# Graph-convolution pass: adjacency loads split into two halves with their own semaphores, and later-layer node stores moved from the sync queue to the scalar queue

A Trainium2 kernel in raw Bass, reviewed for correctness before it was run.

## The reference

~~~python
import numpy as np
import jax
import jax.numpy as jnp
def _softmax(x, axis=-1):
    return jax.nn.softmax(x, axis=axis)
def _gelu(x):
    return jax.nn.gelu(x, approximate=True)
def _silu(x):
    return jax.nn.silu(x)
def _sigmoid(x):
    return jax.nn.sigmoid(x)
def _layernorm(x, axis=-1, eps=1e-05):
    m = jnp.mean(x, axis=axis, keepdims=True)
    v = jnp.var(x, axis=axis, keepdims=True)
    return (x - m) / jnp.sqrt(v + eps)
def _scatter_add(tgt, idx, src, axis=0):
    return tgt.at[idx].add(src)
def _segment_sum(src, seg, n):
    return jax.ops.segment_sum(src, seg, n)
kernel_name = 'mk_gnn_resnorm_d2_gnn_r8_24be26'
def setup_inputs(seed: int=0):
    np.random.seed(seed)
    _w = jnp.asarray
    def _rec_inputs():
        import jax
        import jax.numpy as jnp
        _gk = jax.random.key(seed)
        x = -0.000202 + 1 * jax.random.normal(jax.random.fold_in(_gk, 1), (12500, 64), jnp.float32)
        _s = jax.random.randint(jax.random.fold_in(_gk, 2), (100000,), 0, 12500, jnp.int32)
        _d = jax.random.randint(jax.random.fold_in(_gk, 3), (100000,), 0, 12500, jnp.int32)
        _loop = jnp.arange(12500, dtype=jnp.int32)
        src = jnp.concatenate([_s, _d, _loop])
        dst = jnp.concatenate([_d, _s, _loop])
        _o = jnp.argsort(dst, stable=True)
        src = src[_o]
        dst = dst[_o]
        edge_attr_16 = -5.3897e-05 + 0.999841 * jax.random.normal(jax.random.fold_in(_gk, 11), (212500, 16), jnp.float32)
        return (x, src, dst, edge_attr_16)
    x, src, dst, edge_attr_16 = _rec_inputs()
    def _L0_gnn_setup():
        import jax, jax.numpy as jnp
        import numpy as np
        N, E, D, ED, H, O = (12500, 200000, 64, 16, 64, 64)
        key = jax.random.key(seed)
        ks = jax.random.split(key, 8)
        fan_in = 2 * D + ED
        s = 1.0 / np.sqrt(fan_in)
        return {'x': jax.random.normal(ks[0], (N, D), dtype=jnp.float32), 'edge_attr': jax.random.normal(ks[1], (E, ED), dtype=jnp.float32), 'edge_index': jax.random.randint(ks[2], (2, E), 0, N, dtype=jnp.int32), 'W1': jax.random.normal(ks[3], (fan_in, H), dtype=jnp.float32) * s, 'b1': jnp.zeros((H,), dtype=jnp.float32), 'W2': jax.random.normal(ks[4], (2 * H + ED, H), dtype=jnp.float32) * s, 'b2': jnp.zeros((H,), dtype=jnp.float32), 'W3': jax.random.normal(ks[5], (2 * H + ED, O), dtype=jnp.float32) * s, 'b3': jnp.zeros((O,), dtype=jnp.float32)}
    _L0_gnn_all = _L0_gnn_setup()
    _L0_gnn_in = {k: v for k, v in _L0_gnn_all.items() if k in ('W1', 'b1', 'W2', 'b2', 'W3', 'b3')}
    del _L0_gnn_all
    def _L1_gnn_setup():
        import jax, jax.numpy as jnp
        import numpy as np
        N, E, F, FE, L = (6250, 100000, 64, 16, 2)
        AVG_DEG_LOG = float(np.log(17.0))
        EPS_STD = 1e-05
        EPS_BN = 1e-05
        def _pna_layer(x, src, dst, edge_attr, We, be, Wp, bp, Wo, bo, Wl, bl, g, b):
            n = x.shape[0]
            e = edge_attr @ We.T + be
            m = jnp.concatenate([x[dst], x[src], e], axis=-1) @ Wp.T + bp
            ones = jnp.ones((m.shape[0],), x.dtype)
            cnt = jax.ops.segment_sum(ones, dst, n)
            ssum = jax.ops.segment_sum(m, dst, n)
            denom = jnp.maximum(cnt, 1.0)[:, None]
            mean = ssum / denom
            mean_sq = jax.ops.segment_sum(m * m, dst, n) / denom
            std = jnp.sqrt(jnp.maximum(mean_sq - mean * mean, 0.0) + EPS_STD)
            mn = jax.ops.segment_min(m, dst, n)
            mn = jnp.where(jnp.isfinite(mn), mn, 0.0)
            mx = jax.ops.segment_max(m, dst, n)
            mx = jnp.where(jnp.isfinite(mx), mx, 0.0)
            agg = jnp.concatenate([mean, mn, mx, std, ssum], axis=-1)
            deg = jnp.maximum(cnt, 1.0)[:, None]
            amp = jnp.log(deg + 1.0) / AVG_DEG_LOG
            att = AVG_DEG_LOG / jnp.log(deg + 1.0)
            out = jnp.concatenate([agg, agg * amp, agg * att], axis=-1)
            out = jnp.concatenate([x, out], axis=-1) @ Wo.T + bo
            out = out @ Wl.T + bl
            mu = out.mean(axis=0)
            var = out.var(axis=0)
            out = (out - mu) / jnp.sqrt(var + EPS_BN) * g + b
            return jax.nn.relu(out)
        key = jax.random.key(seed)
        ks = jax.random.split(key, 13)
        s = 0.05
        return {'x': jax.random.normal(ks[0], (N, F), jnp.float32), 'edge_index': jax.random.randint(ks[1], (2, E), 0, N, dtype=jnp.int32), 'edge_attr': jax.random.normal(ks[2], (E, FE), jnp.float32), 'W_edge': s * jax.random.normal(ks[3], (L, F, FE), jnp.float32), 'b_edge': s * jax.random.normal(ks[4], (L, F), jnp.float32), 'W_pre': s * jax.random.normal(ks[5], (L, F, 3 * F), jnp.float32), 'b_pre': s * jax.random.normal(ks[6], (L, F), jnp.float32), 'W_post': s * jax.random.normal(ks[7], (L, F, 16 * F), jnp.float32), 'b_post': s * jax.random.normal(ks[8], (L, F), jnp.float32), 'W_lin': s * jax.random.normal(ks[9], (L, F, F), jnp.float32), 'b_lin': s * jax.random.normal(ks[10], (L, F), jnp.float32), 'bn_gamma': jnp.ones((L, F), jnp.float32), 'bn_beta': jnp.zeros((L, F), jnp.float32)}
    _L1_gnn_all = _L1_gnn_setup()
    _L1_gnn_in = {k: v for k, v in _L1_gnn_all.items() if k in ('W_edge', 'b_edge', 'W_pre', 'b_pre', 'W_post', 'b_post', 'W_lin', 'b_lin', 'bn_gamma', 'bn_beta')}
    del _L1_gnn_all
    return {'x': x, 'src': src, 'dst': dst, 'edge_attr_16': edge_attr_16, 'L0_gnn_W1': _L0_gnn_in['W1'], 'L0_gnn_b1': _L0_gnn_in['b1'], 'L0_gnn_W2': _L0_gnn_in['W2'], 'L0_gnn_b2': _L0_gnn_in['b2'], 'L0_gnn_W3': _L0_gnn_in['W3'], 'L0_gnn_b3': _L0_gnn_in['b3'], 'L1_gnn_W_edge': _L1_gnn_in['W_edge'], 'L1_gnn_b_edge': _L1_gnn_in['b_edge'], 'L1_gnn_W_pre': _L1_gnn_in['W_pre'], 'L1_gnn_b_pre': _L1_gnn_in['b_pre'], 'L1_gnn_W_post': _L1_gnn_in['W_post'], 'L1_gnn_b_post': _L1_gnn_in['b_post'], 'L1_gnn_W_lin': _L1_gnn_in['W_lin'], 'L1_gnn_b_lin': _L1_gnn_in['b_lin'], 'L1_gnn_bn_gamma': _L1_gnn_in['bn_gamma'], 'L1_gnn_bn_beta': _L1_gnn_in['bn_beta']}
def reference(x, src, dst, edge_attr_16, L0_gnn_W1, L0_gnn_b1, L0_gnn_W2, L0_gnn_b2, L0_gnn_W3, L0_gnn_b3, L1_gnn_W_edge, L1_gnn_b_edge, L1_gnn_W_pre, L1_gnn_b_pre, L1_gnn_W_post, L1_gnn_b_post, L1_gnn_W_lin, L1_gnn_b_lin, L1_gnn_bn_gamma, L1_gnn_bn_beta):
    import jax
    import jax.numpy as jnp
    def _L0_gnn_ref(x, edge_attr, edge_index, W1, b1, W2, b2, W3, b3):
        import jax, jax.numpy as jnp
        import numpy as np
        N, E, D, ED, H, O = (12500, 200000, 64, 16, 64, 64)
        src = edge_index[0]
        dst = edge_index[1]
        n_nodes = x.shape[0]
        def conv(h, W, b):
            m = jnp.concatenate([h[dst], h[src], edge_attr], axis=1) @ W + b
            return jax.ops.segment_sum(m, dst, num_segments=n_nodes)
        h = jax.nn.relu(conv(x, W1, b1))
        h = jax.nn.relu(conv(h, W2, b2))
        return conv(h, W3, b3)
    def _L1_gnn_ref(x, edge_index, edge_attr, W_edge, b_edge, W_pre, b_pre, W_post, b_post, W_lin, b_lin, bn_gamma, bn_beta):
        import jax, jax.numpy as jnp
        import numpy as np
        N, E, F, FE, L = (6250, 100000, 64, 16, 2)
        AVG_DEG_LOG = float(np.log(17.0))
        EPS_STD = 1e-05
        EPS_BN = 1e-05
        def _pna_layer(x, src, dst, edge_attr, We, be, Wp, bp, Wo, bo, Wl, bl, g, b):
            n = x.shape[0]
            e = edge_attr @ We.T + be
            m = jnp.concatenate([x[dst], x[src], e], axis=-1) @ Wp.T + bp
            ones = jnp.ones((m.shape[0],), x.dtype)
            cnt = jax.ops.segment_sum(ones, dst, n)
            ssum = jax.ops.segment_sum(m, dst, n)
            denom = jnp.maximum(cnt, 1.0)[:, None]
            mean = ssum / denom
            mean_sq = jax.ops.segment_sum(m * m, dst, n) / denom
            std = jnp.sqrt(jnp.maximum(mean_sq - mean * mean, 0.0) + EPS_STD)
            mn = jax.ops.segment_min(m, dst, n)
            mn = jnp.where(jnp.isfinite(mn), mn, 0.0)
            mx = jax.ops.segment_max(m, dst, n)
            mx = jnp.where(jnp.isfinite(mx), mx, 0.0)
            agg = jnp.concatenate([mean, mn, mx, std, ssum], axis=-1)
            deg = jnp.maximum(cnt, 1.0)[:, None]
            amp = jnp.log(deg + 1.0) / AVG_DEG_LOG
            att = AVG_DEG_LOG / jnp.log(deg + 1.0)
            out = jnp.concatenate([agg, agg * amp, agg * att], axis=-1)
            out = jnp.concatenate([x, out], axis=-1) @ Wo.T + bo
            out = out @ Wl.T + bl
            mu = out.mean(axis=0)
            var = out.var(axis=0)
            out = (out - mu) / jnp.sqrt(var + EPS_BN) * g + b
            return jax.nn.relu(out)
        src, dst = (edge_index[0], edge_index[1])
        for l in range(L):
            x = _pna_layer(x, src, dst, edge_attr, W_edge[l], b_edge[l], W_pre[l], b_pre[l], W_post[l], b_post[l], W_lin[l], b_lin[l], bn_gamma[l], bn_beta[l])
        return x
    edge_index = jnp.stack([src, dst])
    x = _layernorm(x + _L0_gnn_ref(x, edge_attr_16, edge_index, L0_gnn_W1, L0_gnn_b1, L0_gnn_W2, L0_gnn_b2, L0_gnn_W3, L0_gnn_b3), axis=-1)
    x = _layernorm(x + _L1_gnn_ref(x, edge_index, edge_attr_16, L1_gnn_W_edge, L1_gnn_b_edge, L1_gnn_W_pre, L1_gnn_b_pre, L1_gnn_W_post, L1_gnn_b_post, L1_gnn_W_lin, L1_gnn_b_lin, L1_gnn_bn_gamma, L1_gnn_bn_beta), axis=-1)
    return x
_drawn_inputs = setup_inputs
def setup_inputs(seed=0):
    import zlib
    import numpy as np
    out = dict(_drawn_inputs(seed))
    spreads = {'L0_gnn_b1': (0.0, 0.1),
     'L0_gnn_b2': (0.0, 0.537),
     'L0_gnn_b3': (0.0, 0.8),
     'L1_gnn_bn_gamma': (1.0, 0.2),
     'L1_gnn_bn_beta': (0.0, 0.1)}
    factors = {'L1_gnn_b_edge': 4.025, 'L1_gnn_b_post': 8.0, 'L1_gnn_b_lin': 8.0}
    for name, (base, spread) in spreads.items():
        noise = np.random.default_rng([zlib.crc32(name.encode()), seed]).standard_normal(out[name].shape)
        drawn = base * np.exp(spread * noise) if base else spread * noise
        out[name] = jnp.asarray(drawn.astype(out[name].dtype))
    for name, factor in factors.items():
        out[name] = (out[name] * factor).astype(out[name].dtype)
    return out
~~~

## The kernel before

This version passed the check below.

Parts that the change does not touch are left out, as marked.

~~~python
from contextlib import ExitStack
import numpy as np
import concourse.bass as bass
from concourse import mybir
F32 = mybir.dt.float32
I32 = mybir.dt.int32
I16 = mybir.dt.int16
BF16 = mybir.dt.bfloat16
F16 = mybir.dt.float16
ALU = mybir.AluOpType
ACT = mybir.ActivationFunctionType
AX_X = mybir.AxisListType.X
N, E, D, FE = 12500, 212500, 64, 16
P = 128
G = 8
GE = G * P
SLOTS = 4
NG = -(-E // (GE * SLOTS)) * SLOTS
EP = NG * GE
CH = 512
NCH = -(-N // CH)
NP = NCH * CH
assert N + P <= NP
B = CH // P
BLOCKS = -(-N // P)
QUAD = 4
QUADS = NP // P // QUAD
QUAD_BASE = 32
assert QUADS < QUAD_BASE
HB = QUADS * QUAD
TURNS = NG // SLOTS
KC = D + 3 * FE + 1
GC = 11
KINDS = "EPEP"
TURN = len(KINDS)
POS_P = [p for p in range(TURN) if KINDS[p] == "P"]
POS_E = [p for p in range(TURN) if KINDS[p] == "E"]
OF_E = slice(POS_E[0], None, 2)
OF_P = slice(POS_P[0], None, 2)
NQ = len(POS_E)
KT = 38
NGC = TURN * KT
NE = NQ * KT
GEC = GC * P
COLS = NGC * GC
SRC_COLS = COLS + TURN * GC
EA_COLS = COLS + 2 * GC
assert COLS * P >= E and COLS * P >= EP
WIN = 11
HI_A = 46
HI_B = BLOCKS - 2 * HI_A
SUB_B = 6
WX = 4
PARTS = 3 * D
RESET = -float(2.0 ** 127)
EPS_LN = 1e-5
EPS_STD = 1e-5
EPS_BN = 1e-5
AVG_LOG = float(np.log(17.0))
LAYERS = 2
def gate(eng):
    eng.nop(nofuse=True)
class Chip:
# ... lines 64 to 66 left out
    def scope(self, ctx):
# ... lines 68 to 70 left out
        sb = lambda name, shape, dt=F32: ctx.enter_context(nc.sbuf_tensor(name + tag, shape, dt))
        ps = lambda name, shape, dt=F32: ctx.enter_context(nc.psum_tensor(name + tag, shape, dt))
        sems = []
        def sem(name):
            sems.append(nc.alloc_semaphore(name + tag))
# ... lines 76 to 176 left out
def prepare(chip, x_pad, src_cols, dst_pad, dst_cols, heads, col_ends, col_heads, firsts, slot_heads, flags, parts,
            kept, weights):
    nc = chip.nc
    LINE = EP // P
    PIECE = 20
    PIECES = HB // PIECE
    with ExitStack() as ctx:
# ... lines 184 to 256 left out
        def _(sp):
# ... lines 258 to 281 left out
            for rows_of_it, tile in ((kept.ends, pna_ends), (kept.regs, pna_regs)):
                sp.dma_start(rows_of_it, tile[:, :, :]).then_inc(s_kept, 16)
            sp.dma_start(kept.quads, pna_quads[:, :]).then_inc(s_kept, 16)
            count = 48
            for layer, w in enumerate(ws):
                sp.wait_ge(steps[layer].s_done, 1)
                sp.wait_ge(steps[layer].s_one, 2)
                for rows_of_it, tile in zip(kept.weights[layer], w.tiles):
                    sp.dma_start(rows_of_it, tile.ap()).then_inc(s_kept, 16)
                    count += 16
            sp.wait_ge(s_kept, count)
            sp.wait_ge(s_flags, 16)
            sp.wait_ge(s_parts, 16 * PIECES)
# ... lines 295 to 496 left out
def repeats(eng, regs, row, entry, body, most):
    read = lambda r, low, high: eng.value_load(regs[0:1, r, bass.ds(entry, 1)], min_val=low, max_val=high)
    turns = read(row, 1, most)
    with eng.If(turns > 1):
        before = read(row + 1, 0, NGC * most)
        with eng.Fori(1, turns) as n:
            body(n, eng.snap((before + n).with_bounds(min_val=1, max_val=NGC * most)))
def quads_of(eng, table, k):
    both = eng.value_load(table[0:1, bass.ds(k + 1, 1)], min_val=0, max_val=(QUAD_BASE + 1) * QUADS)
    low = eng.snap((both & (QUAD_BASE - 1)).with_bounds(min_val=0, max_val=QUADS))
    return low, eng.snap((both >> 5).with_bounds(min_val=0, max_val=QUADS))
def finished_quads(eng, bounds, body, ready=None):
    low, high = bounds
    with eng.If(high > low):
# ... lines 511 to 514 left out
class DegreeSteps:
# ... lines 516 to 523 left out
    def scalar(self, nc, act):
# ... lines 525 to 531 left out
        for n in range(1, 5):
            act.dma_start(self.view(n), d[:, n, :]).then_inc(self.s_out, 16)
        act.wait_ge(self.s_out, 64)
    def vector(self, v):
        d = self.d
# ... lines 537 to 544 left out
        v.tensor_scalar(d[:, 4, :], d[:, 6, :], 1.0 / AVG_LOG, None, ALU.mult).then_inc(self.s_rows, 1)
        v.wait_ge(self.s_max, 3)
        v.tensor_scalar(d[:, 3, :], d[:, 7, :], AVG_LOG, None, ALU.mult).then_inc(self.s_rows, 1)
def conv_pass(chip, layer, table, src_cols, ea_cols, W, bias, out_rows, counted, degree_rows=None):
    nc = chip.nc
    acc, hs, adj = chip.acc, chip.hs, chip.adj
    first, last = layer == 0, layer == LAYERS
    hots = list(range(TURN)) if first else POS_P
    H = len(hots)
    nth = {pos: n for n, pos in enumerate(hots)}
    M = KC if first else D
    WINDOWS, BASE = (0 if first else 2), 4
    EM = NQ * GC
    SPLIT = 2 * HI_A * WIN
    BANK = HI_A * WIN
    EA = 3 * FE + 1
    WIDE = PARTS + EA + 1 if first else PARTS
    with ExitStack() as ctx:
        sb, ps, sem = chip.scope(ctx)
        idx = sb("idx", [P, len(POS_P), GC], I32)
        data = sb("data", [P, len(POS_P), GC, WIDE], BF16)
        rare_idx = sb("rare_idx", [P, GC], I32)
        rare_data = sb("rare_data", [P, GC, WIDE], BF16)
        rare_hot = sb("rare_hot", [P, GC, P], BF16)
        by_place = sb("by_place", [P, WIDE])
        hot = sb("hot", [P, 2, GC, P], BF16)
        if first:
            low_hot = sb("low_hot", [P, 2, GC, P], F16)
            code = sb("code", [P, 2, GC])
            high_hot = sb("high_hot", [P, 2, BLOCKS * WIN], F16)
        zs = sb("zs", [P, PARTS])
        to_window = sb("to_window", [P, P])
        sums = sb("sums", [KC, QUAD * P])
        h_t = sb("h_t", [D, QUAD * P])
        part_s = sb("part_s", [P, QUAD, D + 1])
        conv = sb("conv", [P, QUAD, D])
        far_low = sb("far_low", [P, P], F16)
        far_high = conv[:, :, :].rearrange("p b f -> p (b f)").bitcast(F16)[:, 0:BLOCKS * WX]
        out = sb("out", [P, 2 * QUAD, D], F32) if last else sb("out", [P, 2 * QUAD, PARTS], BF16)
        wa = sb("wa", [D, D])
        wsum = sb("wsum", [KC, D + 1])
        scratch = sb("scratch", [1, 20])
        far = sb("far", [P, 6, GC])
        near = sb("near", [P, GC])
        far_adj = sb("far_adj", [P, BLOCKS, WX], BF16)
        if first:
            ea = sb("ea", [P, 2, GC, FE])
            rare_ea = sb("rare_ea", [P, GC, FE])
            dense_ea = sb("dense_ea", [P, GC, EA + 1], BF16)
        p_count = ps("p_count", [P, 2, 2, CH])
        p_end = ps("p_end", [P, CH])
        p_z = ps("p_z", [P, CH])
        p_part = ps("p_part", [P, CH])
        p_node = ps("p_node", [P, CH])
        s_idx = [sem(f"s_idx{p}") for p in range(len(POS_P))]
        s_row = [sem(f"s_row{p}") for p in range(len(POS_P))]
        s_w = sem("s_w")
        s_pick = sem("s_pick")
        s_hs = sem("s_hs")
        s_hot = sem("s_hot")
        s_part = sem("s_part")
        s_by_place = sem("s_by_place")
        s_by_feature = sem("s_by_feature")
        s_added = sem("s_added")
        s_hot_x = sem("s_hot_x")
        s_part_x = sem("s_part_x")
        s_added_x = sem("s_added_x")
        s_near = sem("s_near")
        s_idx_x = sem("s_idx_x")
        s_row_x = sem("s_row_x")
        s_ea_x = sem("s_ea_x")
        s_ea_step_x = sem("s_ea_step_x")
        s_code = sem("s_code")
        s_pair = sem("s_pair")
        s_count = sem("s_count")
        s_adj = sem("s_adj")
        s_adj_end = sem("s_adj_end")
        s_kept = [sem(f"s_kept{i}") for i in (0, 1)]
        s_load = [sem(f"s_load{i}") for i in (0, 1)]
        s_ramp = sem("s_ramp")
        s_z = sem("s_z")
        s_zs = sem("s_zs")
        s_to_window = sem("s_to_window")
        s_dense = sem("s_dense")
        s_dense_added = sem("s_dense_added")
        s_far = sem("s_far")
        s_far_pair = sem("s_far_pair")
        s_far_count = sem("s_far_count")
        s_far_adj = sem("s_far_adj")
        s_far_z = sem("s_far_z")
        s_far_zs = sem("s_far_zs")
        s_far_dense = sem("s_far_dense")
        s_far_added = sem("s_far_added")
        s_sums_in = sem("s_sums_in")
# ... lines 639 to 644 left out
        s_step = sem("s_step")
        s_h = sem("s_h")
        s_nodes = sem("s_nodes")
        s_out = sem("s_out")
        s_ea = [sem(f"s_ea{i}") for i in (0, 1)]
        s_ea_step = sem("s_ea_step")
        block = ctx.enter_context(nc.Block())
        degrees = DegreeSteps(sb, sem, acc, degree_rows) if degree_rows is not None else None
        def seldom(eng, kind, body):
            total = eng.value_load(chip.rare[0:1, kind:kind + 1], min_val=0, max_val=NGC * BLOCKS * P)
            with eng.If(total > 0):
                with eng.Fori(0, KT) as k:
# ... lines 657 to 661 left out
        def far_turns(eng, body):
            seldom(eng, 2, lambda k: [repeats(
                eng, chip.eregs, 0, k * NQ + (q + 1), lambda m, x, q=q: body(k, q, m, x), BLOCKS * P // WX + 1)
                for q in range(NQ)])
        done_with = lambda pos: [q for q, p in enumerate(POS_E) if p + 1 == pos]
        dense_before = lambda pos: sum(p + 1 < pos for p in POS_E)
        @block.sync
        def _(sp):
            def load_ea(k, n):
                sp.dma_start(ea[:, n % 2], ea_cols[:, bass.ds(k * (TURN * GC) + n * GC, GC), :])\
                  .then_inc(s_ea[n % 2], 16)
            def store(n):
                sp.wait_ge(s_h, n + 1)
                sp.wait_ge(s_out, n * 16 + 32)
                gate(sp)
                sp.dma_start(out_rows[bass.ds(n * (QUAD * P), QUAD * P), :].rearrange("(c p) f -> p c f", p=P),
                             out[:, bass.ds((n & 1) * QUAD, QUAD), :]).then_inc(s_out, 16)
            def bring(k, q):
                sp.wait_ge(s_z, k * NQ + (q + 1))
                gate(sp)
                sp.dma_start(adj[:, q % 2, :, :].rearrange("p h n -> p (h n)"),
                             counted[bass.ds(k * NQ + q, 1)].rearrange("a p n -> (a p) n")).then_inc(s_load[q % 2], 16)
            def further(k, pos, m, x):
                sp.wait_ge(s_added_x, x)
                gate(sp)
                sp.dma_start(rare_ea[:, :, :], ea_cols[:, bass.ds(k * (TURN * GC) + pos * GC, GC), :]).then_inc(s_ea_x, 16)
            if first:
                for n in (0, 1):
                    load_ea(0, n)
                further_windows_of(sp, further)
            else:
                sp.dma_start(hs[:, :, :], table.rearrange("(c p) f -> p c f", p=P)).then_inc(s_hs, 16)
            with sp.Fori(0, KT) as k:
                for pos in range(TURN):
                    if first:
                        sp.wait_ge(s_ea_step, k * (4 * TURN) + (4 * pos + 4))
                        gate(sp)
                        load_ea(k, pos + 2)
                    elif pos in POS_E:
                        bring(k, POS_E.index(pos))
                    if pos == POS_P[-1]:
                        finished_quads(sp, quads_of(sp, chip.quads, k - 1), store)
            finished_quads(sp, quads_of(sp, chip.quads, KT - 1), store)
            sp.wait_ge(s_out, 32 + 16 * QUADS)
        @block.gpsimd
        def _(pool):
            def further(k, pos, m, x):
                pool.wait_ge(s_idx_x, x)
                gate(pool)
                for j in range(GC):
                    pool.indirect_dma_start(
                        out=rare_data[:, j, 0:PARTS], out_offset=None, in_=table[:, :],
                        in_offset=bass.IndirectOffsetOnAxis(ap=rare_idx[:, j:j + 1], axis=0),
                    ).then_inc(s_row_x, 16)
            further_windows_of(pool, further)
            with pool.Fori(0, KT) as k:
                for p, pos in enumerate(POS_P):
                    pool.wait_ge(s_idx[p], k + 1)
                    pool.wait_ge(s_part, k * H + (nth[pos] + 1))
                    gate(pool)
                    for j in range(GC):
# ... lines 723 to 727 left out
        def _(pe):
            columns = lambda pos: slice(0, WIDE) if pos in POS_P else slice(PARTS, PARTS + EA)
            def rows_of_edges(pos, slot, j):
                return data[:, slot, j, :] if slot is not None else dense_ea[:, j, 0:EA]
            def products(pos, slot):
                par = nth[pos] % 2
                for j in range(GC):
                    mm = pe.matmul(p_part[:, columns(pos)], hot[:, par, j, :],
                                   rows_of_edges(pos, slot, j), start=(j == 0), stop=(j == GC - 1))
                return mm
# ... lines 738 to 770 left out
            def far(k, q, m, x):
# ... lines 772 to 778 left out
                for hi in range(BLOCKS):
                    mm = pe.matmul(p_z[0:WX, 0:PARTS], far_adj[:, hi, :], hs[:, hi, :],
                                   start=(hi == 0), stop=(hi == BLOCKS - 1))
                mm.then_inc(s_far_z, 1)
                pe.wait_ge(s_far_zs, x)
                gate(pe)
                for n in range(3):
                    mm = pe.matmul(p_node[0:D, 0:P], zs[0:WX, n * D:(n + 1) * D], chip.ident[0:WX, :],
                                   start=(n == 0), stop=(n == 2))
                mm.then_inc(s_far_dense, 1)
                pe.wait_ge(s_far_added, x + 1)
                gate(pe)
# ... lines 791 to 798 left out
            def by_window(k, pos, slot):
                n = nth[pos]
                if slot is not None:
                    pe.wait_ge(s_row[slot], k * (16 * GC) + 16 * GC)
                pe.wait_ge(s_hot, k * H + (H + n + 1))
                pe.wait_ge(s_by_place, k * H + (n + 1))
                gate(pe)
                products(pos, slot).then_inc(s_part, 1)
            def dense(k, q, count=True, between={}):
                for i in range(GC):
                    m = q * GC + i
                    if count and first:
                        pe.wait_ge(s_pair, k * EM + (m + 1))
                        pe.wait_ge(s_adj, k * EM + (m + 1))
                        if i == 0:
                            pe.wait_ge(s_adj_end, k * (2 * NQ) + (2 * q + 1))
                        if i == SUB_B:
                            pe.wait_ge(s_adj_end, k * (2 * NQ) + (2 * q + 2))
                        gate(pe)
                        b = i % SUB_B
                        pe.matmul(p_end[:, b * (HI_B * WIN):(b + 1) * (HI_B * WIN)], low_hot[:, q % 2, i, :],
                                  high_hot[:, m % 2, SPLIT:], start=True, stop=True)
                        for a in range(2):
                            mm = pe.matmul(p_count[:, m % 2, a, 0:BANK], low_hot[:, q % 2, i, :],
                                           high_hot[:, m % 2, a * BANK:(a + 1) * BANK], start=True, stop=True)
                        mm.then_inc(s_count, 1)
                    if i == 0 and first:
                        pe.wait_ge(s_adj, k * EM + (q * GC + 2))
                        pe.wait_ge(s_adj_end, k * (2 * NQ) + (2 * q + 1))
                        gate(pe)
                    if i == 0 and not first:
                        pe.wait_ge(s_load[(q + 1) % 2], k * (8 * NQ) + 16 * ((q + 1) // 2 + 1 - q % 2))
                        gate(pe)
                    for hi in range(i * BLOCKS // GC, (i + 1) * BLOCKS // GC):
                        mm = pe.matmul(p_z[:, 0:PARTS], adj[:, (q + 1) % 2, hi, :], hs[:, hi, :],
                                       start=(hi == 0), stop=(hi == BLOCKS - 1))
                    if i in between:
                        between[i]()
                mm.then_inc(s_z, 1)
            def scatter(k, q, added):
                pe.wait_ge(s_zs, k * NQ + (q + 1))
                pe.wait_ge(s_to_window, k * NQ + (q + 1))
                pe.wait_ge(s_dense_added, k * NQ + (q + 1))
                pe.wait_ge(s_nodes, k + 1)
                pe.wait_ge(s_added, added)
                gate(pe)
                for n in range(3):
                    mm = pe.matmul(p_node[0:D, 0:P], zs[:, n * D:(n + 1) * D], to_window[:, :],
                                   start=(n == 0), stop=(n == 2))
                mm.then_inc(s_dense, 1)
            def convolve(n):
                for b in range(QUAD):
                    for m in range(3):
                        at = hs[:, bass.ds(n * QUAD + b, 1), m * D:(m + 1) * D].rearrange("p a f -> p (a f)")
                        mm = pe.matmul(p_z[0:D, b * P:(b + 1) * P], at, chip.identb[:, :], start=(m == 0), stop=(m == 2))
                mm.then_inc(s_turned, 1)
                pe.wait_ge(s_sums_in, n + 1)
                pe.wait_ge(s_part_s, n + 1)
                gate(pe)
                for b in range(QUAD):
                    mm = pe.matmul(p_part[:, b * (D + 1):(b + 1) * (D + 1)], sums[:, b * P:(b + 1) * P], wsum[:, :],
                                   start=True, stop=True)
                mm.then_inc(s_sums, 1)
                pe.wait_ge(s_h_t, n + 1)
                pe.wait_ge(s_conv, n + 1)
                gate(pe)
                for b in range(QUAD):
                    mm = pe.matmul(p_node[:, b * D:(b + 1) * D], h_t[:, b * P:(b + 1) * P], wa[:, :], start=True, stop=True)
                mm.then_inc(s_own, 1)
                pe.wait_ge(s_part_s, n + 2)
                gate(pe)
# ... lines 870 to 904 left out
        def _(act):
# ... lines 906 to 917 left out
            def evacuate(k, q):
                act.wait_ge(s_kept[q % 2], k * (8 * NQ) + (16 * (q // 2) + 16))
                for i in range(GC):
                    m = q * GC + i
# ... lines 922 to 925 left out
            def keep(k, q):
# ... lines 927 to 930 left out
                act.dma_start(counted[bass.ds(k * NQ + q, 1)].rearrange("a p n -> (a p) n"),
                              adj[:, q % 2, :, :].rearrange("p h n -> p (h n)")).then_inc(s_kept[q % 2], 16)
            def copy_places(k, pos):
                n = nth[pos]
                act.wait_ge(s_part, k * H + (H + n + 1))
                act.wait_ge(s_by_feature, k * H + (n + 1))
                gate(act)
                cols = slice(0, WIDE) if pos in POS_P else slice(PARTS, PARTS + EA)
                nc.scalar.copy(by_place[:, cols], p_part[:, cols])\
                  .then_inc(s_by_place, 1)
            def copy_z(k, q):
                act.wait_ge(s_z, k * NQ + (q + 2))
                nc.scalar.copy(zs[:, :], p_z[:, 0:PARTS]).then_inc(s_zs, 1)
            def further(k, pos, m, x):
# ... lines 945 to 947 left out
            def far(k, q, m, x):
                act.wait_ge(s_far_count, x * GC)
                nc.scalar.copy(far_adj[:, :, :], p_count[:, 0, 0, 0:BLOCKS * WX].rearrange("p (h w) -> p h w", w=WX))\
                  .then_inc(s_far_adj, 1)
                act.wait_ge(s_far_z, x)
                nc.scalar.copy(zs[0:WX, :], p_z[0:WX, 0:PARTS]).then_inc(s_far_zs, 1)
            def stage(n):
                act.wait_ge(s_sums, n + 1)
                gate(act)
                nc.scalar.copy(sums[:, :], acc[0:KC, bass.ds(n * (QUAD * P), QUAD * P)]).then_inc(s_sums_in, 1)
                act.wait_ge(s_turned, n + 1)
                nc.scalar.copy(h_t[:, :], p_z[0:D, 0:QUAD * P]).then_inc(s_h_t, 1)
                act.wait_ge(s_sums, n + 2)
                act.wait_ge(s_conv, n + 1)
                nc.scalar.copy(part_s[:, :, :].rearrange("p b f -> p (b f)"), p_part[:, 0:QUAD * (D + 1)])\
                  .then_inc(s_part_s, 1)
            def nodes(k):
                def summed():
                    act.wait_ge(s_added, k * H + 1)
                    act.wait_ge(s_dense_added, k * NQ + 2)
                finished_quads(act, quads_of(act, chip.quads, k - 1), stage, summed)
            further_windows_of(act, further)
            far_turns(act, far)
            with act.Fori(0, KT) as k:
                for pos in range(TURN):
                    if pos in POS_P:
                        p = POS_P.index(pos)
                        act.wait_ge(s_row[p], k * (16 * GC) + 16 * GC)
                        gate(act)
                        nc.scalar.copy(idx[:, p, :], chip.src[:, bass.ds(k * (TURN * GC) + (TURN + pos) * GC, GC)])\
                          .then_inc(s_idx[p], 1)
                        copy_places(k, pos)
                        if pos == POS_P[-1]:
                            nodes(k)
                    else:
                        q = POS_E.index(pos)
                        if first:
                            copy_places(k, pos)
                            evacuate(k, q)
                        copy_z(k, q)
                        if first:
                            keep(k, q)
            copy_z(KT, 0)
            nodes(KT)
            if first:
                for s in s_kept:
                    act.wait_ge(s, 16 + 16 * (NE // 2))
        @block.vector
        def _(v):
            def place_of(k, n):
                return k * TURN + (hots[n] + 2) if n < H else k * TURN + (TURN + hots[n - H] + 2)
            def build_hot(k, n):
                places = chip.place[:, bass.ds(place_of(k, n), 1), :].rearrange("p a j -> p (a j)")
                ramp = chip.ramp16[:, :] if first else p_end[:, 0:P]
                return v.tensor_tensor(hot[:, n % 2], ramp.unsqueeze(1).broadcast_to([P, GC, P]),
                                       places.unsqueeze(2).broadcast_to([P, GC, P]), ALU.is_equal)
            def build_beyond(m):
                for j in range(GC):
                    ins = v.tensor_scalar(rare_hot[:, j, :], chip.ramp16[:, :], near[:, j:j + 1],
                                          chip.shifts[:, bass.ds(m, 1)], ALU.subtract, ALU.is_equal)
# ... lines 1008 to 1022 left out
            def table_free(k, n):
                v.wait_ge(s_part, k * H + (H + n - 1))
            def prepare_hot(k, n, begun=True):
                if begun:
# ... lines 1027 to 1035 left out
            def finish(k, pos, base=None):
# ... lines 1037 to 1042 left out
                v.wait_ge(s_dense_added, k * NQ + (dense_before(pos + 1) + 1))
                v.tensor_tensor(to, to, p_node[0:at, 2 * P:3 * P], ALU.add).then_inc(s_added, 1)
            def further(k, pos, m, x):
                rows, at = (slice(0, M), M) if pos in POS_P else (slice(D, KC), EA)
# ... lines 1047 to 1056 left out
                v.wait_ge(s_part_x, x)
                v.tensor_tensor(to, to, p_part[0:at, 0:P], ALU.add).then_inc(s_added_x, 1)
                v.wait_ge(s_added_x, x + 1)
            def pair(k, q, i):
                m = q * GC + i
                if i == 0:
                    at = bass.ds(k * NQ + (q + 1), 1)
                    gate(v)
                    digits = chip.lo[:, at, :].rearrange("p a j -> p (a j)")
                    v.tensor_copy(code[:, q % 2, :].unsqueeze(1), chip.code[:, at, :]).then_inc(s_code, 1)
                    v.tensor_tensor(low_hot[:, q % 2], chip.ramp16[:, :].unsqueeze(1).broadcast_to([P, GC, P]),
                                    digits.unsqueeze(2).broadcast_to([P, GC, P]), ALU.is_equal)
# ... lines 1069 to 1072 left out
            def evacuate_end(k, q, part):
                i, n = (0, SUB_B) if part == 0 else (SUB_B, GC - SUB_B)
                v.wait_ge(s_count, k * EM + (q * GC + i + n + 2))
                if part == 0:
                    v.wait_ge(s_kept[q % 2], k * (8 * NQ) + (16 * (q // 2) + 16))
                to = adj[:, q % 2, 2 * HI_A:, i * WIN:(i + n) * WIN].rearrange("p h (s w) -> p s h w", w=WIN)
                v.tensor_copy(to, p_end[:, 0:n * HI_B * WIN].rearrange("p (s h w) -> p s h w", s=n, w=WIN))\
# ... lines 1080 to 1123 left out
            def rows(n):
# ... lines 1125 to 1128 left out
                v.wait_ge(s_own, n + 1)
                v.wait_ge(s_h, n)
                v.tensor_tensor(conv[:, :, :], own, part_s[:, :, D:D + 1].broadcast_to([P, QUAD, D]), ALU.mult)\
                 .then_inc(s_step, 1)
                v.wait_ge(s_out, n * 16 + 16)
                if last:
                    v.wait_ge(s_step, n + 1)
                    gate(v)
                    v.tensor_tensor(to, conv[:, :, :], part_s[:, :, 0:D], ALU.add).then_inc(s_conv, 1)
                    v.wait_ge(s_conv, n + 2)
                    v.memset(scratch[:, 0:1], 0.0).then_inc(s_h, 1)
                    return
                v.wait_ge(s_step, n * 4 + 1)
# ... lines 1142 to 1145 left out
                v.wait_ge(s_step, n * 4 + 2)
                gate(v)
                v.scalar_tensor_tensor(out=conv[:, :, :], in0=conv[:, :, :], scalar=0.0, in1=part(0),
                                       op0=ALU.max, op1=ALU.subtract).then_inc(s_step, 1)
                v.wait_ge(s_step, n * 4 + 3)
                gate(v)
                v.tensor_copy(part(1), conv[:, :, :]).then_inc(s_step, 1)
                v.wait_ge(s_step, n * 4 + 4)
                gate(v)
                v.tensor_tensor(part(2), conv[:, :, :], part(1), ALU.subtract).then_inc(s_h, 1)
            def nodes(finished):
                finished_quads(v, finished, rows)
                v.memset(scratch[:, 1:2], 0.0).then_inc(s_nodes, 1)
            begun = ((s_hot, H), (s_count, 2), (s_adj, 2), (s_adj_end, 1), (s_dense_added, 1), (s_added_x, 1),
                     (s_far_added, 1), (s_sums, 1), (s_part_s, 1), (s_conv, 1), (s_out, 32), (s_nodes, 1), (s_z, 1),
                     (s_kept[0], 16), (s_kept[1], 16), (s_load[1], 16), (s_part, H))
            for n, (s, count) in enumerate(begun):
                v.memset(scratch[:, n + 2:n + 3], 0.0).then_inc(s, count)
            if first:
                v.memset(data[:, :, :, WIDE - 2:], 1.0)
                v.memset(dense_ea[:, :, EA - 1:EA], 1.0)
                v.memset(rare_data[:, :, WIDE - 2:], 1.0)
                v.memset(adj[:, 1], 0.0)
                v.memset(adj[:, 0, :, GC * WIN:], 0.0)
            v.memset(scratch[:, 0:1], 0.0).then_inc(s_by_feature, 1)
            v.memset(by_place[:, :], 0.0).then_inc(s_by_place, 1)
            if not first:
                v.wait_ge(s_ramp, 1)
            for n in range(1 if first else 2):
                prepare_hot(0, n, False)
            if first:
# ... lines 1177 to 1256 left out
def residual_norm(chip, a, b_rows, out_rows, w=None, q_rows=None, a_rows=None):
    nc = chip.nc
    PIECES = 5
    W = NP // P // PIECES
    with ExitStack() as ctx:
# ... lines 1262 to 1293 left out
        def _(sp):
# ... lines 1295 to 1298 left out
            for n in range(PIECES):
                sp.wait_ge(s_norm, n + 1)
                sp.dma_start(view(out_rows, n), piece(b, n)).then_inc(s_out, 16)
            if w:
                def store(c, i, n):
                    sp.wait_ge(s_stage, c + 1)
                    gate(sp)
                    sp.dma_start(rows_of(q_rows, c), q_stage[:, i]).then_inc(s_q_out[i], 16)
                pipeline(sp, (0, store))
                for i in (0, 1):
                    sp.wait_ge(s_q_out[i], final_count(i))
            sp.wait_ge(s_out, 16 * PIECES)
        @block.gpsimd
        def _(pool):
# ... lines 1313 to 1394 left out
def pna_pass(chip, w, q_rows, src_cols, ea_blocks, flags, x_rows, node_rows):
    nc = chip.nc
    acc = chip.acc2
    with ExitStack() as ctx:
# ... lines 1399 to 1460 left out
        LOADS = 6 * 16
# ... lines 1462 to 1516 left out
        def _(pe):
# ... lines 1518 to 1541 left out
            def sum_stage(e, slot, turn=None):
# ... lines 1543 to 1551 left out
                gate(pe)
                maxima(0, par).then_inc(s_part, 1)
                def more(n, x):
                    pe.wait_ge(s_hot_x, x)
# ... lines 1556 to 1652 left out
        def _(v):
# ... lines 1654 to 1662 left out
            def finish(e, par):
                base = load_entry(chip, v, 2, e, 0, N)
                v.wait_ge(s_part, e + 1)
                v.wait_ge(s_added, e + 1)
                add(base, 0, 0).then_inc(s_added, 1)
# ... lines 1668 to 1693 left out
            def of_nodes(n):
# ... lines 1695 to 1705 left out
                v.tensor_tensor(moments[low, :], scales[high, :], p_wide[high, :], ALU.mult)
                v.tensor_tensor(own[low, :], scales[low, :], p_att, ALU.mult).then_inc(s_z, 1)
                v.wait_ge(s_z, n * 2 + 1)
                v.tensor_tensor(moments[low, :], moments[low, :], own[low, :], ALU.add).then_inc(s_z, 1)
                v.wait_ge(s_z, n * 2 + 2)
                gate(v)
                v.scalar_tensor_tensor(out=acc[low, 0, at_nodes(n)], in0=p_wide[low, :], scalar=w.post_bias[:, 0:1],
# ... lines 1713 to 1715 left out
            for n, (s, count) in enumerate(((s_t, SLOTS), (s_bcopy, 1), (s_added_x, 1), (s_nodes, 1), (s_loads, 16))):
                v.memset(scratch[:, n:n + 1], 0.0).then_inc(s, count)
            v.memset(t3[:, SLOTS - 1], 0.0)
            v.memset(hot[:, 1], 0.0).then_inc(s_hot, 1)
            v.memset(scratch[:, 7:8], 0.0).then_inc(s_ready, 1)
            v.memset(run[:, 1, :], 0.0).then_inc(s_run, 1)
            v.memset(acc[:, :, :], 0.0).then_inc(s_added, 1)
# ... lines 1723 to 1727 left out
def batch_norm(chip, w, out_rows=None, out_chip=None, next_w=None, q_rows=None):
    nc = chip.nc
    x = chip.acc2[0:D, 0, 0:N]
    HALF = N // 2
    with ExitStack() as ctx:
# ... lines 1733 to 1757 left out
        def _(act):
            nc.scalar.activation(chip.acc2[0:D, 1, HALF:N], x[:, HALF:], ACT.Identity,
                                 accum_out=total[:, 1:2]).then_inc(s_half, 1)
            act.wait_ge(s_half, 1)
            act.wait_ge(s_mean, 1)
            nc.scalar.activation(chip.acc2[0:D, 1, 0:N], x, ACT.Square, bias=c[:, 1:2],
# ... lines 1764 to 1796 left out
        def _(v):
            v.memset(c[:, 5:6], EPS_BN)
            v.tensor_reduce(total[:, 0:1], x[:, 0:HALF], AX_X, ALU.add).then_inc(s_v, 1)
            v.wait_ge(s_v, 1)
            v.wait_ge(s_half, 1)
            v.tensor_tensor(c[:, 0:1], total[:, 0:1], total[:, 1:2], ALU.add).then_inc(s_v, 1)
            v.wait_ge(s_v, 2)
# ... lines 1804 to 1822 left out
        def _(sp):
            def store(c, i, n):
                if out_chip is None:
                    sp.wait_ge(s_stage, c + 1)
                    gate(sp)
                    sp.dma_start(rows_of(out_rows, c), stage[:, i]).then_inc(s_out[i], 16)
                if next_w:
                    sp.wait_ge(s_q_stage, c + 1)
                    gate(sp)
                    sp.dma_start(rows_of(q_rows, c), q_stage[:, i]).then_inc(s_q_out[i], 16)
            if out_chip is None:
                pipeline(sp, (3, store))
                for i in (0, 1):
                    sp.wait_ge(s_out[i], final_count(i))
                    if next_w:
                        sp.wait_ge(s_q_out[i], final_count(i))
def load_shared(chip, ws, kept):
    nc = chip.nc
    with ExitStack() as ctx:
# ... lines 1842 to 1845 left out
        def _(sp):
            count = 0
            for w, held in zip(ws, kept.weights):
                for tile, rows in zip(w.tiles, held):
                    sp.dma_start(tile.ap(), rows).then_inc(s_kept, 16)
                    count += 16
            for tile, rows in ((chip.ends, kept.ends), (chip.regs, kept.regs)):
                sp.dma_start(tile[:, :, :], rows).then_inc(s_kept, 16)
                count += 16
            sp.dma_start(chip.nodes[:, :], kept.quads).then_inc(s_kept, 16)
            count += 16
            sp.wait_ge(s_kept, count)
class Kept:
    def __init__(self, nc):
        held = lambda name, shape, dt=F32: nc.dram_tensor(name, shape, dt, kind="Internal").ap()
# ... lines 1861 to 1868 left out
def gnn(nc, x_pad, src_cols, dst_pad, dst_cols, heads, col_ends, col_heads, firsts, slot_heads, ea_cols, ea_blocks,
        W1, b1, W2, b2, W3, b3, We, be, Wp, bp, Wo, bo, Wl, bl, bn_g, bn_b, out):
    chip = Chip(nc)
    flags = nc.dram_tensor("flags", [EP], BF16, kind="Internal").ap()
    rows = nc.dram_tensor("node_rows", [5, NP], F32, kind="Internal").ap()
    hs = [nc.dram_tensor(f"h{n}_parts", [HB * P, PARTS], BF16, kind="Internal").ap() for n in range(3)]
    h3 = nc.dram_tensor("h3_rows", [HB * P, D], F32, kind="Internal").ap()
    x1 = nc.dram_tensor("x1_rows", [NP, D], F32, kind="Internal").ap()
    x2 = nc.dram_tensor("x2_rows", [NP, D], F32, kind="Internal").ap()
    q_rows = nc.dram_tensor("q_rows", [NP, D], F32, kind="Internal").ap()
    counted = nc.dram_tensor("counted", [NE, P, BLOCKS * P], BF16, kind="Internal").ap()
# ... lines 1880 to 1926 left out
_NAMES = ["L0_gnn_W1", "L0_gnn_b1", "L0_gnn_W2", "L0_gnn_b2", "L0_gnn_W3", "L0_gnn_b3",
          "L1_gnn_W_edge", "L1_gnn_b_edge", "L1_gnn_W_pre", "L1_gnn_b_pre", "L1_gnn_W_post",
          "L1_gnn_b_post", "L1_gnn_W_lin", "L1_gnn_b_lin", "L1_gnn_bn_gamma", "L1_gnn_bn_beta"]
def kernel(**inputs):
# ... lines 1931 to 1965 left out
    for name, a in arrays_in.items():
        arrays[f"in_{name}"] = a
        args.append(nc.dram_tensor(f"in_{name}", a.shape, _mybir.dt.from_np(a.dtype), kind="ExternalInput").ap())
    args.append(nc.dram_tensor("out_0", (NP, D), _mybir.dt.float32, kind="ExternalOutput").ap())
# ... lines 1970 to 1973 left out
~~~

## The change

In layers 1 and 2, each window's adjacency counts come back from DRAM as two 49-block halves. The first half can be reloaded once the tensor engine has finished reading those blocks, and the matmuls can start when only that half has landed. The node-row stores of those layers move to the scalar engine's queue, so a wait for finished rows no longer delays the next adjacency load. The arithmetic is meant to stay the same.

~~~diff
--- before.py
+++ after.py
@@ -556,8 +556,9 @@
     WINDOWS, BASE = (0 if first else 2), 4
     EM = NQ * GC
     SPLIT = 2 * HI_A * WIN
     BANK = HI_A * WIN
+    HALF = BLOCKS // 2
     EA = 3 * FE + 1
     WIDE = PARTS + EA + 1 if first else PARTS
     with ExitStack() as ctx:
         sb, ps, sem = chip.scope(ctx)
@@ -582,9 +583,9 @@
         far_high = conv[:, :, :].rearrange("p b f -> p (b f)").bitcast(F16)[:, 0:BLOCKS * WX]
         out = sb("out", [P, 2 * QUAD, D], F32) if last else sb("out", [P, 2 * QUAD, PARTS], BF16)
         wa = sb("wa", [D, D])
         wsum = sb("wsum", [KC, D + 1])
-        scratch = sb("scratch", [1, 20])
+        scratch = sb("scratch", [1, 24])
         far = sb("far", [P, 6, GC])
         near = sb("near", [P, GC])
         far_adj = sb("far_adj", [P, BLOCKS, WX], BF16)
         if first:
@@ -619,9 +620,10 @@
         s_count = sem("s_count")
         s_adj = sem("s_adj")
         s_adj_end = sem("s_adj_end")
         s_kept = [sem(f"s_kept{i}") for i in (0, 1)]
-        s_load = [sem(f"s_load{i}") for i in (0, 1)]
+        s_load = [[sem(f"s_load{i}{half}") for half in (0, 1)] for i in (0, 1)]
+        s_half = sem("s_half")
         s_ramp = sem("s_ramp")
         s_z = sem("s_z")
         s_zs = sem("s_zs")
         s_to_window = sem("s_to_window")
@@ -676,12 +678,14 @@
                 gate(sp)
                 sp.dma_start(out_rows[bass.ds(n * (QUAD * P), QUAD * P), :].rearrange("(c p) f -> p c f", p=P),
                              out[:, bass.ds((n & 1) * QUAD, QUAD), :]).then_inc(s_out, 16)
             def bring(k, q):
-                sp.wait_ge(s_z, k * NQ + (q + 1))
-                gate(sp)
-                sp.dma_start(adj[:, q % 2, :, :].rearrange("p h n -> p (h n)"),
-                             counted[bass.ds(k * NQ + q, 1)].rearrange("a p n -> (a p) n")).then_inc(s_load[q % 2], 16)
+                for half, (s_free, at) in enumerate(((s_half, slice(0, HALF)), (s_z, slice(HALF, BLOCKS)))):
+                    sp.wait_ge(s_free, k * NQ + (q + 1))
+                    gate(sp)
+                    sp.dma_start(adj[:, q % 2, at, :].rearrange("p h n -> p (h n)"),
+                                 counted[bass.ds(k * NQ + q, 1), :, at.start * P:at.stop * P].rearrange("a p n -> (a p) n"))\
+                      .then_inc(s_load[q % 2][half], 16)
             def further(k, pos, m, x):
                 sp.wait_ge(s_added_x, x)
                 gate(sp)
                 sp.dma_start(rare_ea[:, :, :], ea_cols[:, bass.ds(k * (TURN * GC) + pos * GC, GC), :]).then_inc(s_ea_x, 16)
@@ -698,12 +702,13 @@
                         gate(sp)
                         load_ea(k, pos + 2)
                     elif pos in POS_E:
                         bring(k, POS_E.index(pos))
-                    if pos == POS_P[-1]:
+                    if first and pos == POS_P[-1]:
                         finished_quads(sp, quads_of(sp, chip.quads, k - 1), store)
-            finished_quads(sp, quads_of(sp, chip.quads, KT - 1), store)
-            sp.wait_ge(s_out, 32 + 16 * QUADS)
+            if first:
+                finished_quads(sp, quads_of(sp, chip.quads, KT - 1), store)
+                sp.wait_ge(s_out, 32 + 16 * QUADS)
         @block.gpsimd
         def _(pool):
             def further(k, pos, m, x):
                 pool.wait_ge(s_idx_x, x)
@@ -825,14 +830,16 @@
                     if i == 0 and first:
                         pe.wait_ge(s_adj, k * EM + (q * GC + 2))
                         pe.wait_ge(s_adj_end, k * (2 * NQ) + (2 * q + 1))
                         gate(pe)
-                    if i == 0 and not first:
-                        pe.wait_ge(s_load[(q + 1) % 2], k * (8 * NQ) + 16 * ((q + 1) // 2 + 1 - q % 2))
-                        gate(pe)
                     for hi in range(i * BLOCKS // GC, (i + 1) * BLOCKS // GC):
+                        if hi in (0, HALF) and not first:
+                            pe.wait_ge(s_load[(q + 1) % 2][hi // HALF], k * (8 * NQ) + 16 * ((q + 1) // 2 + 1 - q % 2))
+                            gate(pe)
                         mm = pe.matmul(p_z[:, 0:PARTS], adj[:, (q + 1) % 2, hi, :], hs[:, hi, :],
                                        start=(hi == 0), stop=(hi == BLOCKS - 1))
+                        if hi == HALF - 1:
+                            mm.then_inc(s_half, 1)
                     if i in between:
                         between[i]()
                 mm.then_inc(s_z, 1)
             def scatter(k, q, added):
@@ -960,8 +967,17 @@
                 act.wait_ge(s_sums, n + 2)
                 act.wait_ge(s_conv, n + 1)
                 nc.scalar.copy(part_s[:, :, :].rearrange("p b f -> p (b f)"), p_part[:, 0:QUAD * (D + 1)])\
                   .then_inc(s_part_s, 1)
+                if not first:
+                    store(n)
+            def store(n):
+                act.wait_ge(s_h, n + 1)
+                gate(act)
+                act.wait_ge(s_out, n * 16 + 32)
+                gate(act)
+                act.dma_start(out_rows[bass.ds(n * (QUAD * P), QUAD * P), :].rearrange("(c p) f -> p c f", p=P),
+                              out[:, bass.ds((n & 1) * QUAD, QUAD), :]).then_inc(s_out, 16)
             def nodes(k):
                 def summed():
                     act.wait_ge(s_added, k * H + 1)
                     act.wait_ge(s_dense_added, k * NQ + 2)
@@ -988,8 +1004,10 @@
                         if first:
                             keep(k, q)
             copy_z(KT, 0)
             nodes(KT)
+            if not first:
+                act.wait_ge(s_out, 32 + 16 * QUADS)
             if first:
                 for s in s_kept:
                     act.wait_ge(s, 16 + 16 * (NE // 2))
         @block.vector
@@ -1157,9 +1175,10 @@
                 finished_quads(v, finished, rows)
                 v.memset(scratch[:, 1:2], 0.0).then_inc(s_nodes, 1)
             begun = ((s_hot, H), (s_count, 2), (s_adj, 2), (s_adj_end, 1), (s_dense_added, 1), (s_added_x, 1),
                      (s_far_added, 1), (s_sums, 1), (s_part_s, 1), (s_conv, 1), (s_out, 32), (s_nodes, 1), (s_z, 1),
-                     (s_kept[0], 16), (s_kept[1], 16), (s_load[1], 16), (s_part, H))
+                     (s_kept[0], 16), (s_kept[1], 16), (s_load[1][0], 16), (s_load[1][1], 16), (s_half, 1),
+                     (s_part, H))
             for n, (s, count) in enumerate(begun):
                 v.memset(scratch[:, n + 2:n + 3], 0.0).then_inc(s, count)
             if first:
                 v.memset(data[:, :, :, WIDE - 2:], 1.0)
~~~

## The check

The check is the build for the chip, then a run in the instruction-level simulator with its race detector on. The run must end, and the outputs must be finite and agree with the reference within bounds. The ways it can end:

A. it passes
B. a data race: two accesses to the same memory (SBUF, PSUM or DRAM) that nothing orders, a PSUM bank conflict among them
C. a semaphore race: a wait that different increments can meet, or an increment or clear that is not ordered with a wait and can change what the wait sees
D. deadlock or hang: instructions wait on each other for ever, whether the build finds the cycle, the simulator stops, or the run times out
E. NaN or inf turns up in an output or on the way
F. wrong values: finite, but they differ from the reference by more than the check allows
G. a read of memory that was never written or still holds another tile's data, or an access out of bounds
H. the build refuses the kernel: no space, an operand or instruction that the hardware rules do not allow, or a check of the builder such as low-precision accumulation
I. the chip stops the program with an error

## The review, before the run

Constants: `NQ` = 2, `H` = 2 in later layers, `GC` = 11, `BLOCKS` = 98, `HALF` = 49, `KT` = 38, `QUADS` = 25.

**Adjacency data, write after read.** `dense(k, q)` reads `adj[:, (q+1)%2]`, and `bring(k, q)` refills `adj[:, q%2]`, which the preceding dense read. Half 0 waits for `s_half >= 2k+q+1`. With one starting count, that means every earlier dense has passed block 48. Half 1 uses `s_z` with the same count. The tensor engine completes matmuls in order, so block 48's increment covers blocks 0 to 48. The halves are disjoint. Safe.

**Adjacency data, read after write.** The waits stand at `hi in (0, HALF)`, and `hi // HALF` gives 0 and 1. Both values fall correctly: 49 lies in `i == 5` (blocks 44 to 52).
- For q = 0 the threshold on `s_load[1][half]` is 16k+16: the starting 16 plus k loads.
- For q = 1 it is 16k+16 on `s_load[0][half]`, which is k+1 loads.
- The tail dense at k = `KT` waits for the last load of each half.

Each load semaphore has one DMA in flight at a time. Safe.

**Shapes.** `counted[..., at.start * P:at.stop * P]` is [1, 128, 6272] and merges to [128, 6272], matching the adj slice. `begun` grows to 19 entries, so the last scratch column is 20 of 24. Safe.

**Accumulation.** Matmul order, `start` and `stop` are unchanged, so the values should be unchanged.

**Stores on the scalar queue.** `store(n)` waits for `s_h >= n+1`, then `s_out >= 16n+32`, so stores 0 to n-1 have landed. `rows(n)` reuses a half of `out` after `s_out >= 16n+16`, when stores up to n-2 have landed. The final wait, 32+16*25, matches 25 stores.

For deadlock, the `s_h` wait comes after the `part_s` copy. The visible part of `rows(n)` needs only `s_own`, earlier `s_h` and older stores. No visible line makes it need a later scalar copy. The wait is longer than before but not circular.

**Semaphore starting counts.** This deserves the least trust. `s_half` has two sources: a vector memset in `begun`, and the tensor engine's `mm.then_inc(s_half, 1)`. The first `sp.wait_ge(s_free, k * NQ + (q + 1))` asks for 1, which either increment alone would meet. The question is therefore whether the vector increment is ordered before the tensor engine's first one.

The older `s_z` had that order. Its entry stands before `(s_load[1], 16)` in `begun`, and the first dense waited for that load count before any matmul.

Now the entries run `(s_load[1][0], 16), (s_load[1][1], 16), (s_half, 1)`. In layers 1 and 2, `dense(0, 0)` waits only for `s_load[1][0] >= 16`, runs blocks 0 to 48 and increments `s_half`. The wait on `s_load[1][1]` comes at block 49, after the increment, and even that entry precedes the `s_half` memset. So neither wait proves the memset has happened.

In layer 0 the `s_pair` and `s_adj` waits give the order, and nobody waits on `s_half` there. In later layers position 0 is an E position that is not in `hots`. A `by_window` with its `s_hot` wait would therefore not be expected before the first dense. An earlier wait, or a `between` entry at `i <= 4`, could sit in the omitted tensor-engine lines, but no visible line supplies one.

In simulated time the tensor engine presumably first waits for the large `hs` load, so the memset wins. The data would then be right, and even the other order would let sync load a free buffer. A detector that works from ordering rather than time would still report a wait that two unordered increments can meet.

The other starting counts close: `s_load[1][0]` gets its first DMA after `s_half >= 2`, `s_load[1][1]` after `s_z >= 2`, and `s_out` after 32.

Chances: A 0.42, B 0.04, C 0.43, D 0.05, E 0.01, F 0.01, G 0.01, H 0.02, I 0.01.

Forecast: C

## The result

The version failed with a semaphore race.

~~~text
SemaphoreRace: PE (I-6248) increments semaphore 131:s_half_7 from 1 to 2 and is not ordered after SP (I-5258)'s wait for it >= 1, which can be met by DVE (I-7360) (incremented it to 1) and also by this update: on hardware the wait may pass after either.
~~~

## The repair

A later version passed the same check. Against the failing version:

~~~diff
--- before.py
+++ after.py
@@ -1170,19 +1170,19 @@
                 v.tensor_copy(part(1), conv[:, :, :]).then_inc(s_step, 1)
                 v.wait_ge(s_step, n * 4 + 4)
                 gate(v)
                 v.tensor_tensor(part(2), conv[:, :, :], part(1), ALU.subtract).then_inc(s_h, 1)
             def nodes(finished):
                 finished_quads(v, finished, rows)
                 v.memset(scratch[:, 1:2], 0.0).then_inc(s_nodes, 1)
             begun = ((s_hot, H), (s_count, 2), (s_adj, 2), (s_adj_end, 1), (s_dense_added, 1), (s_added_x, 1),
                      (s_far_added, 1), (s_sums, 1), (s_part_s, 1), (s_conv, 1), (s_out, 32), (s_nodes, 1), (s_z, 1),
-                     (s_kept[0], 16), (s_kept[1], 16), (s_load[1][0], 16), (s_load[1][1], 16), (s_half, 1),
+                     (s_kept[0], 16), (s_kept[1], 16), (s_half, 1), (s_load[1][0], 16), (s_load[1][1], 16),
                      (s_part, H))
             for n, (s, count) in enumerate(begun):
                 v.memset(scratch[:, n + 2:n + 3], 0.0).then_inc(s, count)
             if first:
                 v.memset(data[:, :, :, WIDE - 2:], 1.0)
                 v.memset(dense_ea[:, :, EA - 1:EA], 1.0)
                 v.memset(rare_data[:, :, WIDE - 2:], 1.0)
                 v.memset(adj[:, 1], 0.0)
                 v.memset(adj[:, 0, :, GC * WIN:], 0.0)
~~~

## Why

**The fault.** `s_half` has two sources. The vector engine gives it a starting count through the entry `(s_half, 1)` in `begun`. The tensor engine adds one per `dense` at block 48, with `if hi == HALF - 1:` and `mm.then_inc(s_half, 1)`. The reader is the sync engine in `bring`: `sp.wait_ge(s_free, k * NQ + (q + 1))`.

For k = 0, q = 0 and the first half, that wait asks for 1. Here either source's first increment can supply it: the starting count is not ordered before the tensor engine's first increment.

**Why nothing orders them.** The vector engine issues the `begun` entries in list order, and the failing list reads `(s_load[1][0], 16), (s_load[1][1], 16), (s_half, 1)`. In the later layers the first `dense` waits at block 0 for `s_load[1][0]` to reach 0 + 16 × (0 + 1 − 0) = 16. That shows only that the vector engine has reached that entry.

The tensor engine then runs blocks 0 to 48 and increments `s_half`. Its wait on `s_load[1][1]` comes at block 49, after the increment. Even that wait covers only an entry in front of `(s_half, 1)`. So the starting count and the first block-48 increment are unordered.

**The message.** The starting count is 1 and each `dense` adds one, so PE's change "from 1 to 2" is its first increment. SP's "wait for it >= 1" is the first-half wait at k = 0, q = 0. In this run the vector engine came first: "DVE (I-7360) (incremented it to 1)". The race is reported from missing order, because the wait could also be met "by this update". Only the later layers call `bring`, so the report belongs to one of them.

The old `s_z` count did not have this gap. Its entry stood before `(s_load[1], 16)`, and the first later-layer `dense` waited for that load count before any matmul. The change added a count of the same kind but listed it behind the entries that the tensor engine waits for.

**The repair.** The only edited line of the repair puts `(s_half, 1)` in front of `(s_load[1][0], 16), (s_load[1][1], 16)`. The wait for 16 on `s_load[1][0]` now shows that the vector engine has already made its `s_half` increment. That wait precedes block 0, and therefore block 48.

The tensor engine's first increment can then only take the count from 1 to 2, and the wait for 1 has a single possible source. This is a real ordering, carried by a wait that was already there, so it cures the race rather than hiding it.

The move past `s_load[1][0]` is the part that matters. Standing in front of `s_load[1][1]` alone would not help, since that wait comes after the increment (not run). The two load entries keep their order relative to each other. The repair leaves the split DMA, the scratch size and the store moved to the scalar queue as they were, and that version passes.

**What is not settled.** The run names `s_half_7` without saying which later layer that is. Tensor-engine lines are omitted, but the report shows that none of them supplied the missing order.

## On a chip

By the code shown, only the checker objects. The starting count adds exactly one, so a wait for c always means at least c − 1 tensor-engine increments, which is all the refill needs; a late starting count could only delay a load. This rests on the counts in the code, not on a skill page or a chip run.

## The review in hindsight

The review named the cause and forecast C, narrowly over A (0.43 against 0.42). The deciding step was to list who increments `s_half` and ask what puts the vector increment first. It compared the `begun` order with the tensor engine's waits: "The wait on `s_load[1][1]` comes at block 49, after the increment, and even that entry precedes the `s_half` memset."

It also saw that `s_z` had been protected by its place in the list. It expected the memset to win in simulated time, and the message bears that out: DVE brought the count to 1 before PE raised it to 2.

The near-even split came from tensor-engine lines that are left out, which could have held an earlier wait. Its remark that the other order would still find a free buffer spoke of the first load, but its write-after-read paragraph had already counted the one starting increment against every wait, `2k+q+1`.

## What to carry to other kernels

When a semaphore gets a starting count from one engine and running counts from another, find the wait that places the starting count before the other engine's first increment. Where a list of starting counts is meant to give that order, check that the new entry comes before an entry that the other engine waits for ahead of that increment. When one semaphore is split into several, redo this check, because a wait moved to a later point no longer covers an increment in front of it. A run in which the starting count happens to arrive first does not close the question for a checker that looks for ordering.
